# A change to a kernel

A Trainium2 kernel in Tile for eight cores. Each change is traced through the code before it is run; then its result is given, and at the end why.

## The inputs

From the reference program:

~~~python
kernel_name = 'mk_adj_preln_d2_adj_r2_426c06'
_drawn_inputs = setup_float32
def setup_float32(seed: int=0):
    np.random.seed(seed)
    _w = jnp.asarray
    def _rec_inputs():
        import jax
        import jax.numpy as jnp
        _gk = jax.random.key(0)
        x = -0.000929 + 1 * jax.random.normal(jax.random.fold_in(_gk, 1), (8192, 64), jnp.float32)
        _a = jax.random.bernoulli(jax.random.fold_in(_gk, 2), 0.000244141, (8192, 8192))
        _a = jnp.logical_or(_a, jnp.eye(8192, dtype=bool))
        _af = _a.astype(jnp.float32)
        _af = _af * jax.random.uniform(jax.random.fold_in(_gk, 3), (8192, 8192), jnp.float32, 0.05, 1)
        adj = _af
        return (x, adj)
    x, adj = _rec_inputs()
    def _L0_gnn_setup():
        import jax, jax.numpy as jnp
        import numpy as np
        HOP = 2
        N = 8192
        HIDDEN = 64
        key = jax.random.key(0)
        k1, k2, k3 = jax.random.split(key, 3)
        user_embs = jax.random.normal(k1, (N, HIDDEN), dtype=jnp.float32)
        adj = jax.random.uniform(k2, (N, N), dtype=jnp.float32)
        limit = float(np.sqrt(6.0 / (2 * HIDDEN + HIDDEN)))
        W = jax.random.uniform(k3, (HOP, 2 * HIDDEN, HIDDEN), dtype=jnp.float32, minval=-limit, maxval=limit)
        return {'user_embs': user_embs, 'adj': adj, 'W': W}
    _L0_gnn_all = _L0_gnn_setup()
    _L0_gnn_in = {k: v for k, v in _L0_gnn_all.items() if k in ('W',)}
    del _L0_gnn_all
    def _L1_gnn_setup():
        import jax, jax.numpy as jnp
        import numpy as np
        N = 8192
        NFEAT = 64
        NHID = 64
        key = jax.random.key(0)
        k1, k2, k3, k4 = jax.random.split(key, 4)
        x = jax.random.normal(k1, (N, NFEAT), dtype=jnp.float32)
        adj_matrix = jax.random.uniform(k2, (N, N), dtype=jnp.float32)
        degree_norm = jax.random.uniform(k3, (N, 1), dtype=jnp.float32)
        W = jax.random.normal(k4, (NFEAT, NHID), dtype=jnp.float32) / np.sqrt(NFEAT)
        b = jnp.zeros((NHID,), dtype=jnp.float32)
        return {'x': x, 'adj_matrix': adj_matrix, 'degree_norm': degree_norm, 'W': W, 'b': b}
    _L1_gnn_all = _L1_gnn_setup()
    _L1_gnn_in = {k: v for k, v in _L1_gnn_all.items() if k in ('W', 'b')}
    del _L1_gnn_all
    return {'x': x, 'adj': adj, 'L0_gnn_W': _L0_gnn_in['W'], 'L1_gnn_W': _L1_gnn_in['W'], 'L1_gnn_b': _L1_gnn_in['b']}
def setup_float32(seed=0):
    import zlib
    import numpy as np
    out = dict(_drawn_inputs(seed))
    spreads = {'L1_gnn_b': (0.0, 0.1)}
    factors = {}
    for name, (base, spread) in spreads.items():
        noise = np.random.default_rng([zlib.crc32(name.encode()), seed]).standard_normal(out[name].shape)
        drawn = base * np.exp(spread * noise) if base else spread * noise
        out[name] = jnp.asarray(drawn.astype(out[name].dtype))
    for name, factor in factors.items():
        out[name] = (out[name] * factor).astype(out[name].dtype)
    return out
def setup_inputs():
    return {k: jnp.asarray(v).astype(jnp.bfloat16) for k, v in setup_float32(0).items()}
~~~

## The kernel

This version passes the check below.

~~~python
import concourse.bass as bass
import concourse.tile as tile
from concourse import mybir
from concourse.masks import make_identity
BF = mybir.dt.bfloat16
FP = mybir.dt.float32
ALU = mybir.AluOpType
ACT = mybir.ActivationFunctionType
ENG = mybir.EngineType
GROUPS = [list(range(8))]
EPS = 1e-5
ZSCALE = 3.4e38
ZVAL = 1.1283791671
NSG = 3
ROUND = 12582912.0
def input_shard_spec():
    return {}
def kernel(tc, ins, outs):
    nc = tc.nc
    x, adj, W0, W1, bias = (ins[k] for k in ("x", "adj", "L0_gnn_W", "L1_gnn_W", "L1_gnn_b"))
    out = outs[0]
    pid_sp = nc.sync.partition_id()
    adj_v = adj[:, :].rearrange("(q i s) (b f) -> s b i q f", i=32, s=64, b=4)
    x_v = x[:, :].rearrange("(p s) f -> p s f", s=64)
    out_v = out[:, :].rearrange("(p r s) f -> p r s f", r=8, s=8)
    with (
        tc.sbuf_pool(name="const", bufs=1) as const,
        tc.sbuf_pool(name="big", bufs=1) as big,
        tc.sbuf_pool(name="work", bufs=2) as work,
        tc.psum_pool(name="hop", bufs=4) as hop,
        tc.psum_pool(name="misc", bufs=2) as misc,
    ):
        Y1 = const.tile([128, 8, 512], BF, name="Y1")
        Y2A = const.tile([128, 8, 192], BF, name="Y2A")
        Y2 = {i: const.tile([128, 8, 64], BF, name="Y2_%d" % i) for i in range(5, 8)}
        Y2B = const.tile([128, 8, 128], BF, name="Y2B")
        stages = [const.tile([128, 2048], BF, name="st_%d" % i) for i in range(7)]
        nst = [0]
        pieces = ((0, 1), (1, 2), (2, 4), (4, 6), (6, 8))
        H3 = [Y1[:].rearrange("p r f -> p (r f)")[:, 512 * a:512 * b].rearrange("p (r f) -> p r f", r=8)
              for a, b in pieces]
        G = [stages[i][:].rearrange("p (r f) -> p r f", r=8) for i in range(2)]
        dests = [Y1[:], Y2A[:], Y2B[:]] + [y[:] for y in Y2.values()] + H3 + G
        xo = const.tile([128, 8, 64], BF, name="xo")
        nc.sync.dma_start(out=xo[:], in_=x_v[:, bass.ds(pid_sp * 8, 8), :])
        wl = const.tile([128, 5, 64], BF, name="wl")
        for hh in range(2):
            sl = slice(64 * hh, 64 * hh + 64)
            nc.gpsimd.dma_start(out=wl[sl, 0:4, :], in_=W0[:, :, :].rearrange("k (u f) m -> f (k u) m", f=64))
            nc.gpsimd.dma_start(out=wl[sl, 4, :], in_=W1[:, :])
        brow = const.tile([1, 2, 64], BF, name="brow")
        for hh in range(2):
            nc.gpsimd.dma_start(out=brow[:, hh, :], in_=bias[None, :])
        ident = const.tile([128, 128], BF, name="ident")
        mhalf = const.tile([128, 8], FP, name="mhalf")
        nc.gpsimd.memset(mhalf[:], -0.5)
        warm = const.tile([128, 2], FP, name="warm")
        nc.scalar.activation(warm[:, 0:1], mhalf[:, 0:1], ACT.Derivative_Erf)
        make_identity(nc, ident[:])
        ones = const.tile([128, 128], BF, name="ones")
        nc.gpsimd.memset(ones[:], 1.0)
        identf = const.tile([128, 128], FP, name="identf")
        make_identity(nc, identf[:])
        selq = const.tile([128, 32], FP, name="selq")
        for b in range(4):
            nc.gpsimd.tensor_copy(selq[32 * b:32 * b + 32, :], identf[32 * b:32 * b + 32, 32 * b:32 * b + 32])
        BD = const.tile([128, 5, 128], BF, name="BD")
        nc.gpsimd.memset(BD[:], 0.0)
        for hh in range(2):
            sl = slice(64 * hh, 64 * hh + 64)
            nc.scalar.copy(BD[sl, 0:5, sl], wl[sl, :, :])
        W0T, WL = BD[:, 0, :], BD[:, 4, :]
        AT = big.tile([128, 8, 32, 256], BF, name="AT")
        AT32 = AT[:].bitcast(FP)
        with (
            tc.collective(replica_groups=GROUPS, shared_outs=dests, sems=16) as cc,
            tc.manual_schedule(engines={ENG.PE, ENG.DVE, ENG.Activation, ENG.Pool}),
        ):
            S_Y1, S_Y2, S_H3, S_G = cc.sems[0], cc.sems[1:6], cc.sems[6:11], cc.sems[11:16]
            def exchange(dst, src, sem):
                inc = cc.remote_dma_broadcast_einops(dst, src, remote_sem=sem, repeat="R p f -> S p R f")
                cc.wait_inc(sem, inc, acquire=[dst])
            def load(s, q):
                st = stages[nst[0] % 7]
                nst[0] += 1
                nc.sync.dma_start(
                    out=st[:], in_=adj_v[bass.ds(pid_sp * 8 + s, 1), :, :, q, :].rearrange("o b i f -> (o b) i f"))
                return st
            dact = const.tile([128, 4, 8], FP, name="dact")
            nc.gpsimd.memset(dact[:], 0.0)
            def transpose(st, s, q):
                nc.vector.transpose(
                    out=AT32[:, (s % 2) * 4 + s // 2, :, 32 * q:32 * q + 32],
                    in_=st[:].bitcast(FP).rearrange("p (j J) -> p J j", J=32),
                )
            dzero = const.tile([128, 4, 8], FP, name="dzero")
            nc.gpsimd.memset(dzero[:], 2048.0 * ZVAL)
            def count_zeros(st, s, q):
                sg = work.tile([128, 2048], BF, tag="sg", name="sg", bufs=NSG)
                nc.scalar.activation(sg[:], st[:], ACT.Derivative_Erf, scale=ZSCALE, accum_out=dzero[:, q, s:s + 1])
            def count_act(st, s, q):
                sg = work.tile([128, 2048], BF, tag="sg", name="sg", bufs=NSG)
                nc.scalar.activation(sg[:], st[:], ACT.Sign)
                yield
                nc.scalar.activation(sg[:], sg[:], ACT.Square, accum_out=dact[:, q, s:s + 1])
            def count_dve(st, s, q):
                nc.vector.tensor_scalar(st[:], st[:], 0.0, 0.0, ALU.not_equal, ALU.add, accum_out=dact[:, q, s:s + 1])
            def hop_block(pt, Y, lo, sp, s, start, stop, col=None):
                col = s % 2 if col is None else col
                sl = slice(64 * col, 64 * col + 64)
                for R in range(8):
                    c = 8 * R + sp
                    nc.tensor.matmul(
                        pt[:, sl], AT[:, (s % 2) * 4 + s // 2, c // 2, c % 2::2], Y[:, R, lo:lo + 64],
                        start=start and R == 0, stop=stop and R == 7, skip_group_check=True)
            pre = const.tile([128, 8, 64], FP, name="pre")
            cpad = [const.tile([128, 2, 64], BF, name="cpad_%d" % i) for i in range(2)]
            def ln_stats(src, n, dt):
                st6 = work.tile([128, n, 6], FP, tag="ln6_%d" % n, name="ln6", bufs=4 if n < 8 else 1)
                mv = work.tile([128, n, 2], FP, tag="lnmv_%d" % n, name="lnmv", bufs=4 if n < 8 else 1)
                for i in range(n):
                    nc.vector.bn_stats(st6[:, i, :], src[:, i, :])
                for i in range(n):
                    nc.vector.bn_aggr(mv[:, i, :], st6[:, i, :])
                if n == 8:
                    cen = pre
                elif n == 1:
                    cen = cpad.pop(0)
                else:
                    cen = work.tile([128, n, 64], dt, tag="lnc_%d" % n, name="lnc", bufs=3)
                for i in range(n):
                    nc.vector.tensor_scalar(cen[:, i, :], src[:, i, :], mv[:, i, 0:1], 0.0, ALU.subtract, ALU.max)
                ve = work.tile([128, n], FP, tag="lnve_%d" % n, name="lnve", bufs=4 if n < 8 else 1)
                nc.vector.tensor_scalar(ve[:], mv[:, :, 1], EPS, None, ALU.add)
                rs = work.tile([128, n], FP, tag="lnrs_%d" % n, name="lnrs", bufs=4 if n < 8 else 1)
                nc.gpsimd.tensor_tensor(rs[:], ve[:], mhalf[:, 0:n], ALU.pow)
                return cen, rs
            h0 = const.tile([128, 8, 64], BF, name="h0")
            cen0, rs0 = ln_stats(xo, 8, FP)
            sts = {(0, q): load(0, q) for q in range(4)}
            transpose(sts[0, 0], 0, 0)
            transpose(sts[0, 1], 0, 1)
            for i in range(8):
                nc.vector.tensor_scalar(h0[:, i, :], cen0[:, i, :], rs0[:, i:i + 1], None, ALU.mult)
            h0T = const.tile([128, 4, 128], BF, name="h0T")
            ps = misc.tile([128, 512], BF, tag="m", name="ps_t")
            for t in range(4):
                nc.tensor.transpose(ps[:, t * 128:(t + 1) * 128], h0[:, 2 * t:2 * t + 2, :], ident[:])
            nc.scalar.copy(h0T[:].rearrange("p a b -> p (a b)"), ps[:])
            ps = misc.tile([128, 512], FP, tag="m", name="ps_y")
            for t in range(4):
                nc.tensor.matmul(ps[:, t * 128:(t + 1) * 128], h0T[:, t, :], W0T, start=True, stop=True)
            y1 = const.tile([128, 512], BF, name="y1")
            nc.scalar.copy(y1[:], ps[:])
            exchange(Y1[:], y1[:], S_Y1)
            ps = misc.tile([128, 64], FP, tag="m", name="ps_br")
            nc.tensor.matmul(ps[:], ones[0:1, :], brow[:, 0, :], start=True, stop=True)
            brep = const.tile([128, 64], FP, name="brep")
            nc.scalar.copy(brep[:], ps[:])
            x1 = const.tile([128, 4, 128], BF, name="x1")
            nc.gpsimd.memset(x1[:], 0.0)
            for c in cpad:
                nc.gpsimd.memset(c[:], 0.0)
            x1T = const.tile([128, 4, 128], BF, name="x1T")
            nc.gpsimd.memset(x1T[:], 0.0)
            y2 = const.tile([128, 8, 64], BF, name="y2")
            pt2 = [hop.tile([128, 128], FP, tag="hop", name="hop2") for _ in range(4)]
            acc1 = []
            def hop1(s):
                t, half = s // 2, s % 2
                sl = slice(64 * half, 64 * half + 64)
                if s in (0, 3):
                    acc1.append(hop.tile([128, 192], FP, tag="h1a", name="h1a", bufs=1))
                if s < 5:
                    pt = acc1[s // 3][:, 64 * (s % 3):64 * (s % 3) + 64]
                else:
                    pt = hop.tile([128, 64], FP, tag="hop1", name="hop1", bufs=1)[:]
                nc.tensor.matmul(pt, h0T[:, t, :], BD[:, 1, sl], start=s in (0, 3, 5, 6, 7), stop=False,
                                 skip_group_check=True)
                for c in range(64):
                    R, sp = c // 8, c % 8
                    nc.tensor.matmul(
                        pt, AT[:, half * 4 + t, c // 2, c % 2::2], Y1[:, R, 64 * sp:64 * sp + 64],
                        start=False, stop=(c == 63 and s in (2, 4, 5, 6, 7)), skip_group_check=True)
                return pt
            def post_batch(lo, hi, Y, sem):
                n, t0 = hi - lo, lo // 2
                ts = range(t0, (hi + 1) // 2)
                nc.scalar.activation(x1[:].rearrange("p a b -> p (a b)")[:, 64 * lo:64 * hi],
                                     acc1[lo // 3][:, 0:64 * n], ACT.Tanh)
                ps = misc.tile([128, 256], BF, tag="m", name="ps_x1")
                for t in ts:
                    nc.tensor.transpose(ps[:, 128 * (t - t0):128 * (t - t0) + 128], x1[:, t, :], ident[:])
                yield
                nc.scalar.copy(x1T[:, t0:t0 + len(ts), :].rearrange("p a b -> p (a b)"), ps[:, 0:128 * len(ts)])
                ps = misc.tile([128, 256], FP, tag="m", name="ps_y2")
                for t in ts:
                    a, b = max(lo, 2 * t), min(hi, 2 * t + 2)
                    nc.tensor.matmul(ps[:, 64 * (a - lo):64 * (b - lo)], x1T[:, t, :],
                                     BD[:, 2, 64 * (a - 2 * t):64 * (b - 2 * t)], start=t == t0,
                                     stop=t == ts[-1], skip_group_check=True)
                ya = y2[:, lo:hi, :].rearrange("p a b -> p (a b)")
                nc.scalar.copy(ya, ps[:, 0:64 * n])
                exchange(Y[:], ya, sem)
            def post1(s, pt):
                t, half = s // 2, s % 2
                sl = slice(64 * half, 64 * half + 64)
                nc.scalar.activation(x1[:, t, sl], pt, ACT.Tanh)
                ps = misc.tile([128, 128], BF, tag="m", name="ps_x1")
                nc.tensor.transpose(ps[:], x1[:, t, :], ident[:])
                yield
                nc.scalar.copy(x1T[sl, t, :], ps[sl, :])
                ps = misc.tile([128, 64], FP, tag="m", name="ps_y2")
                nc.tensor.matmul(ps[:], x1T[:, t, :], BD[:, 2, sl], start=True, stop=True)
                nc.scalar.copy(y2[:, s, :], ps[:])
                exchange(Y2[s][:], y2[:, s, :], S_Y2[s - 3])
            def hop2(sp, s, stop=False):
                Y, lo = (Y2A, 64 * sp) if sp < 3 else (Y2B, 64 * (sp - 3)) if sp < 5 else (Y2[sp], 0)
                hop_block(pt2[s // 2], Y, lo, sp, s, sp == 0 and s % 2 == 0, stop)
            def residual2(s):
                sl = slice(64 * (s % 2), 64 * (s % 2) + 64)
                nc.tensor.matmul(pt2[s // 2][:, sl], x1T[:, s // 2, :], BD[:, 3, sl], start=False, stop=False,
                                 skip_group_check=True)
            fill = []
            def run(n=99):
                while fill and n > 0:
                    hop2(*fill.pop(0))
                    n -= 1
            late = {
                3: [(sp, s) for s in range(4) for sp in range(3)],
                4: [(sp, 4) for sp in range(3)],
                5: [(sp, 5) for sp in range(3)] + [(sp, s) for sp in (3, 4) for s in range(6)],
                6: [(sp, 6) for sp in range(5)] + [(5, s) for s in range(7)],
            }
            ZEROS = {(s, q) for s in range(4) for q in range(3)} | {(4, 0)}
            SIGNS = {(5, 1), (5, 2), (5, 3), (6, 0)}
            COUNTS = {(s, 3) for s in range(4)} | {(4, 1)}
            squares = []
            GATE = {}
            gate = const.tile([1, 1], BF, name="gate")
            pend = None
            for s in range(8):
                for q in range(4):
                    if (s, q) in GATE:
                        nc.sync.dma_start(out=gate[:], in_=y2[0:1, GATE[s, q], 0:1])
                    if (s, q) not in sts:
                        sts[s, q] = load(s, q)
                    st = sts[s, q]
                    if s > 0 or q >= 2:
                        transpose(st, s, q)
                    if (s, q) in ZEROS:
                        count_zeros(st, s, q)
                        if (s, q) in ((3, 0), (4, 0)):
                            nc.scalar.activation(warm[:, 1:2], mhalf[:, 0:1], ACT.Tanh)
                    elif (s, q) in COUNTS:
                        count_dve(st, s, q)
                    elif (s, q) == (6, 0):
                        next(squares.pop(0), None)
                    elif (s, q) in SIGNS:
                        squares.append(count_act(st, s, q))
                        next(squares[-1])
                    if (s, q) == (4, 3):
                        count_dve(sts[4, 2], 4, 2)
                    if (s, q) == (5, 1):
                        count_dve(sts[4, 3], 4, 3)
                    if (s, q) == (5, 3):
                        count_dve(sts[5, 0], 5, 0)
                    if q == 0 and pend is not None:
                        run(2)
                        next(pend)
                        run(2)
                        next(pend, None)
                        pend = None
                        if s == 6:
                            squares.append(count_act(st, s, q))
                            next(squares[-1])
                            next(squares.pop(0), None)
                        while s == 7 and squares:
                            next(squares.pop(0), None)
                    if q == 0:
                        run(4 if s == 4 else 99)
                pt = hop1(s)
                if s == 2:
                    pend = post_batch(0, 3, Y2A, S_Y2[0])
                elif s == 4:
                    pend = post_batch(3, 5, Y2B, S_Y2[1])
                elif s > 4:
                    pend = post1(s, pt)
                fill += late.get(s, [])
            for q in range(4):
                count_dve(sts[7, q], 7, q)
            hop2(6, 0)
            next(pend)
            hop2(6, 1)
            hop2(6, 2)
            for _ in pend:
                pass
            assert not squares
            for s in range(3, 7):
                hop2(6, s)
            for s in range(8):
                residual2(s)
            hop2(0, 7)
            xn = const.tile([128, 8, 64], FP, name="xn")
            zz = const.tile([128, 8, 64], BF, name="zz")
            base = const.tile([128, 8, 64], FP, name="base")
            x2s = y1[:].rearrange("p (a b) -> p a b", a=8)
            def x2_tanh(a, b):
                c = 64 * (a % 2)
                nc.scalar.activation(x2s[:, a:b, :].rearrange("p a b -> p (a b)"),
                                     pt2[a // 2][:, c:c + 64 * (b - a)], ACT.Tanh)
            def x2_stats(a, b):
                nc.vector.tensor_tensor(xn[:, a:b, :], x2s[:, a:b, :], xo[:, a:b, :], ALU.add)
                return ln_stats(xn[:, a:b, :], b - a, BF)
            def z_block(k, cen, rs):
                a, b = pieces[k]
                n = 64 * (b - a)
                pc = hop.tile([128, 128], BF, tag="hop1", name="ps_c", bufs=1)
                nc.tensor.transpose(pc[:], cen[:].rearrange("p a b -> p (a b)"), ident[:])
                cT = work.tile([128, 128], BF, tag="cT", name="cT")
                nc.scalar.copy(cT[:], pc[:])
                yield
                ps = misc.tile([128, 128], FP, tag="m", name="ps_z")
                nc.tensor.matmul(ps[:, 0:n], cT[:], WL[:, 0:n], start=True, stop=True)
                for z in range(b - a):
                    nc.scalar.mul(zz[:, a + z, :], ps[:, 64 * z:64 * z + 64], rs[:, z:z + 1])
                exchange(H3[k], zz[:, a:b, :].rearrange("p a b -> p (a b)"), S_H3[k])
                yield
                for z in range(b - a):
                    nc.scalar.mul(base[:, a + z, :], ps[:, 64 * z:64 * z + 64], rs[:, z:z + 1])
            pt3 = []
            def hop3(sp, s, stop=False):
                k = next(i for i, (a, b) in enumerate(pieces) if a <= sp < b)
                hop_block(pt3[s % 4], H3[k], 64 * (sp - pieces[k][0]), sp, s, sp == 0 and s < 4, stop, s // 4)
            def hop3_rest(s):
                for sp in range(3, 8):
                    hop3(sp, s, stop=(sp == 7 and s >= 4))
            hop2(7, 0)
            x2_tanh(0, 1)
            hop2(1, 7)
            hop2(2, 7)
            hop2(7, 1, stop=True)
            x2_tanh(1, 2)
            z0 = z_block(0, *x2_stats(0, 1))
            hop2(3, 7)
            hop2(4, 7)
            next(z0)
            hop2(7, 2)
            hop2(7, 3, stop=True)
            x2_tanh(2, 4)
            next(z0)
            z1 = z_block(1, *x2_stats(1, 2))
            hop2(5, 7)
            next(z1)
            next(z0, None)
            hop2(7, 4)
            hop2(7, 5, stop=True)
            x2_tanh(4, 6)
            next(z1)
            z2 = z_block(2, *x2_stats(2, 4))
            hop2(6, 7)
            hop2(7, 6)
            next(z2)
            next(z1, None)
            hop2(7, 7, stop=True)
            x2_tanh(6, 8)
            pt3.extend(hop.tile([128, 128], FP, tag="hop", name="hop3") for _ in range(4))
            hop3(0, 0)
            next(z2)
            z3 = z_block(3, *x2_stats(4, 6))
            z4 = z_block(4, *x2_stats(6, 8))
            hop3(0, 1)
            hop3(0, 2)
            next(z3)
            next(z2, None)
            hop3(0, 3)
            hop3(0, 4)
            next(z3)
            hop3(0, 5)
            hop3(0, 6)
            next(z4)
            next(z3, None)
            hop3(0, 7)
            hop3(1, 0)
            next(z4)
            next(z4, None)
            for q in range(1, 4):
                count_dve(sts[6, q], 6, q)
            rnd = work.tile([128, 4, 8], FP, tag="rnd", name="rnd", bufs=1)
            nc.vector.tensor_scalar(rnd[:], dzero[:], 1.0 / ZVAL, ROUND, ALU.mult, ALU.add)
            nc.vector.tensor_scalar(rnd[:], rnd[:], -1.0, ROUND + 2048.0, ALU.mult, ALU.add)
            nc.vector.tensor_tensor(dact[:], dact[:], rnd[:], ALU.add)
            nc.vector.tensor_tensor(base[:], base[:], brep[:].unsqueeze(1).to_broadcast([128, 8, 64]), ALU.add)
            for s in range(1, 8):
                hop3(1, s)
            for s in range(7):
                hop3(2, s)
            hop3(2, 7)
            dn = misc.tile([128, 8], FP, tag="m", name="ps_dn")
            for q in range(4):
                nc.tensor.matmul(dn[32 * q:32 * q + 32, :], selq[:], dact[:, q, :],
                                 start=True, stop=True, skip_group_check=True)
            for sp in range(3, 6):
                hop3(sp, 0)
            hop3(6, 0)
            hop3(7, 0)
            dnat = const.tile([128, 8], FP, name="dnat")
            nc.vector.tensor_scalar(dnat[:], dn[:], 1.0, None, ALU.max)
            nc.gpsimd.tensor_tensor(dnat[:], dnat[:], mhalf[:], ALU.pow)
            nc.vector.tensor_scalar(dnat[:], dnat[:], -1.0, None, ALU.mult)
            og = const.tile([128, 8, 64], BF, name="og")
            for t in range(4):
                for s in (2 * t, 2 * t + 1):
                    if s > 0:
                        hop3_rest(s)
                    col = 64 * (s // 4)
                    nc.vector.scalar_tensor_tensor(
                        pre[:, s, :], pt3[s % 4][:, col:col + 64], dnat[:, s:s + 1], base[:, s, :], ALU.mult, ALU.add)
                    nc.vector.scalar_tensor_tensor(og[:, s, :], pre[:, s, :], 0.0, xn[:, s, :], ALU.max, ALU.add)
                    if t == 3:
                        lo = 64 * (s - 4)
                        exchange(G[1][:, :, lo:lo + 64], og[:, s, :], S_G[s - 3])
                if t < 3:
                    exchange(G[t // 2][:, :, 128 * (t % 2):128 * (t % 2) + 128],
                             og[:, 2 * t:2 * t + 2, :].rearrange("p a b -> p (a b)"), S_G[t])
                if t % 2 == 1:
                    nc.sync.dma_start(
                        out=out_v[:, :, 2 * t - 2:2 * t + 2, :].rearrange("p r s f -> p r (s f)"), in_=G[t // 2])
~~~

## The check

Each version is built for the chip and then run in the instruction-level simulator with its race detector on. The run must end, and the outputs must be finite and agree with the reference within bounds. A version can fail by a data race, a semaphore race, a deadlock, NaN or inf, wrong values, a read of memory that it has not written, or a refusal by the build. The simulator fills memory that was never written with NaN and refuses most reads of bytes that still belong to an earlier tile. Tile gives a tile its slot at its first write; tiles of one tag take their slots in the order in which the code first writes them, while other ready work may be reordered; a deadlock over slots is found when the kernel is built.

## Change 1, to the kernel above

~~~diff
--- before.py
+++ after.py
@@ -11,7 +11,7 @@
 EPS = 1e-5
 ZSCALE = 3.4e38
 ZVAL = 1.1283791671
-NSG = 3
+NSG = 5
 ROUND = 12582912.0
 def input_shard_spec():
     return {}
@@ -96,10 +96,10 @@
             dzero = const.tile([128, 4, 8], FP, name="dzero")
             nc.gpsimd.memset(dzero[:], 2048.0 * ZVAL)
             def count_zeros(st, s, q):
-                sg = work.tile([128, 2048], BF, tag="sg", name="sg", bufs=NSG)
+                sg = work.tile([128, 2048], mybir.dt.int8, tag="sg", name="sg", bufs=NSG)
                 nc.scalar.activation(sg[:], st[:], ACT.Derivative_Erf, scale=ZSCALE, accum_out=dzero[:, q, s:s + 1])
             def count_act(st, s, q):
-                sg = work.tile([128, 2048], BF, tag="sg", name="sg", bufs=NSG)
+                sg = work.tile([128, 2048], mybir.dt.int8, tag="sg", name="sg", bufs=NSG)
                 nc.scalar.activation(sg[:], st[:], ACT.Sign)
                 yield
                 nc.scalar.activation(sg[:], sg[:], ACT.Square, accum_out=dact[:, q, s:s + 1])
@@ -233,16 +233,12 @@
                 6: [(sp, 6) for sp in range(5)] + [(5, s) for s in range(7)],
             }
             ZEROS = {(s, q) for s in range(4) for q in range(3)} | {(4, 0)}
-            SIGNS = {(5, 1), (5, 2), (5, 3), (6, 0)}
+            SIGNS = {(5, 1), (5, 2), (5, 3)}
             COUNTS = {(s, 3) for s in range(4)} | {(4, 1)}
             squares = []
-            GATE = {}
-            gate = const.tile([1, 1], BF, name="gate")
             pend = None
             for s in range(8):
                 for q in range(4):
-                    if (s, q) in GATE:
-                        nc.sync.dma_start(out=gate[:], in_=y2[0:1, GATE[s, q], 0:1])
                     if (s, q) not in sts:
                         sts[s, q] = load(s, q)
                     st = sts[s, q]
@@ -254,8 +250,6 @@
                             nc.scalar.activation(warm[:, 1:2], mhalf[:, 0:1], ACT.Tanh)
                     elif (s, q) in COUNTS:
                         count_dve(st, s, q)
-                    elif (s, q) == (6, 0):
-                        next(squares.pop(0), None)
                     elif (s, q) in SIGNS:
                         squares.append(count_act(st, s, q))
                         next(squares[-1])
@@ -274,6 +268,7 @@
                         if s == 6:
                             squares.append(count_act(st, s, q))
                             next(squares[-1])
+                            next(squares.pop(0), None)
                             next(squares.pop(0), None)
                         while s == 7 and squares:
                             next(squares.pop(0), None)
~~~

### Trace

1. Hunks, in order.
   - `NSG = 3` becomes 5: the `bufs` of pool tag `sg` in `work`.
   - `count_zeros` and `count_act`: `sg` goes from BF to `mybir.dt.int8`, shape [128, 2048] kept. Touches the output of Derivative_Erf and of Sign, and the input and output of Square.
   - `SIGNS` loses (6, 0). `GATE`, the `gate` tile and the `if (s, q) in GATE` DMA go.
   - The branch `elif (s, q) == (6, 0): next(squares.pop(0), None)` goes.
   - A second `next(squares.pop(0), None)` is added in the `s == 6` part of the pend block.
   No semaphore and no PSUM tile is named in any hunk.

2. Space for `sg`. Before, 3 slots x 2048 x 2 bytes = 12288 bytes per partition. Now 5 x 2048 x 1 = 10240. Both tile() calls of the tag carry the same dtype, so the slot is 2048 bytes. The pool shrinks by 2048 bytes, and the `gate` tile is gone too.

3. Does Derivative_Erf into int8 spoil the count of zeros? `count_zeros` computes with `scale=ZSCALE`: an input 0 gives f(0) = 1.1283791671. A non-zero entry, at least about 0.05 and at most 1, becomes 1.7e37 to 3.4e38, finite in fp32, and gives 0. The stored byte is 1 or 0, but nobody reads `sg` after `count_zeros`; only `accum_out=dzero[...]` is used, and dzero is FP. If the accumulator summed stored bytes, a row of 2047 zeros would give 2047, and 2047 / 1.12838 is about 1814, which makes the count wrong by over 200. The Trainium skill, on the activation tables page, says that the accumulator output adds the fp32 results along the free dimension, so the sum is 2047 x 1.12838 whatever the output dtype. The `rnd` lines then divide by ZVAL, round, and take 2048 minus it: 1. The narrow output does not enter the number.

4. Do Sign and Square survive int8? Adjacency entries are 0 or in (0, 1], so Sign gives 0 or 1, each exact in int8. `nc.scalar.activation(sg[:], sg[:], ACT.Square, accum_out=dact[:, q, s:s + 1])` reads those bytes as integers 0 and 1, computes in fp32, and adds 0 or 1. The sum, at most 2048, is exact in fp32. Input and output share address, dtype and step, so element i overwrites only element i.

5. Is int8 legal there? The operands are SBUF. The element alignment rule lets a 1-byte dtype start anywhere; the 4-byte write rule concerns PSUM only and no `sg` lies in PSUM. The accumulators stay fp32 tiles, so no narrow accumulation is introduced. 2048 elements along the free dimension is unchanged.

6. Generators by hand. `count_act` runs Sign on the first next, Square on the second, which ends it.
   - (5,1): append, Sign; squares = [51]. (5,2): [51, 52]. (5,3): [51, 52, 53].
   - (6,0): not in ZEROS, COUNTS or SIGNS, and the old elif is absent, so nothing happens there. Then q == 0 and `pend` is post1(5, pt), set after hop1(5) by `elif s > 4`, so the block runs: append count_act(st, 6, 0) and its Sign, [51, 52, 53, 60]. Two pops run Square 51 and Square 52, leaving [53, 60].
   - (7,0): pend is post1(6), the while loop runs Square 53 and 60, leaving [].
   `assert not squares` holds. Each of the four Squares runs once.

7. Had (6,0) stayed in SIGNS without the elif, it would be counted twice; its removal closes that. Coverage of the 32 blocks: ZEROS has 13 (s 0..3, q 0..2, and (4,0)); COUNTS has 5; (4,2), (4,3), (5,0) go to DVE by name; (5,1), (5,2), (5,3), (6,0) to Sign/Square; (6,1..3) and (7,0..3) to DVE at the end. 13 + 5 + 3 + 4 + 3 + 4 = 32. No dact element has two writers besides the Pool memset at the start.

8. Can the slots of `sg` deadlock? Sign 60 is now issued on ACT before Square 51. With the old three slots, tiles 51, 52, 53 would hold all of them and Sign 60 would wait on a Square behind it in the in-order queue: a cycle. Five slots: 13 zero tiles use slots 0,1,2,3,4,0,...; the thirteenth (4,0) takes slot 2. Then 51 takes 3, 52 takes 4, 53 takes 0, 60 takes 1. Slot 1's previous tile is the twelfth, (3,2), finished on ACT long before. At most four are live at once, below `NSG = 5`, so no wait on a later instruction arises.

9. Are stage buffers reused too early or too late? Load index is 4s + q, slot index mod 7. (6,0) is 24, slot 3, next used by 31 = (7,3). Its readers are the transpose and Sign 60, both issued before load (7,3), so Tile's dependency orders them. (5,1) is 21, slot 0, next used by 28 = (7,0); its readers are the transpose and Sign 51. Square reads only `sg`, so moving Square 51 later holds no stage and blocks no load. Load (6,0) itself waits for (4,1) at 17, whose transpose and count_dve are already issued on DVE. No cycle.

10. What does the moved Square cross on ACT? Formerly Square 51 stood before the post1(5) work; now it follows Tanh, the x1T copy and the y2 copy, and comes after `exchange(Y2[5][:], ...)`. Those use x1, x1T, y2 and `hop` and `misc` PSUM; Square uses sg and dact. Nothing in post1 waits for dact. Its first reader is the `tensor_tensor(dact[:], dact[:], rnd[:], ALU.add)` on DVE, far later, and Tile draws that cross-engine dependency. Sign 60 lies between, but writes no accumulator, and each Square names its own `accum_out`.

11. Removed gate: GATE was empty, so the DMA was never emitted and no increment or wait goes with it. No remaining line names `gate` or `GATE`. The `G` views of stages 0 and 1 are still read last by count_dve of (7,0) and (7,1), which precede x2_stats on DVE and hence every H3 exchange of this core; that order is untouched.

12. Weighing. Two places could have failed: the accumulator after a narrow output, closed by the fp32 sum taken into `dzero`, and four live `sg` tiles, closed by `NSG = 5`. The riskiest new access is Sign 60's write into an `sg` slot ahead of Square 51, and the slot count closes it. The residual doubt is an unseen builder rule on int8 activation output. The forecast is that the version will pass.

Verdict before the run: it passes the check (chance of passing: 91 in 100).

### Result

The version passed the check.

## Why change 1 passed

A near version deadlocked:

~~~text
concourse.bass_interp.DeadlockException: Deadlock detected!
Tile sg_910 (needed by I-911, InstActivation from kernel.py::103) is waiting for a slot of tag 'sg' (without tag= or offset=, a tile's tag is its name) of pool 'work' (bufs=3); all of that tag's slots are held by sg_789, sg_794, sg_798.
If the tiles on a line above must be live at the same time, raise bufs= for their tag or give some of them another tag.
Core 0, ins I-912, InstActivation from kernel.py::105 deadlocked waiting for instruction I-911, InstActivation from kernel.py::103 to start in instruction I-912
[cut]
~~~

From that version to this one:

~~~diff
--- before.py
+++ after.py
@@ -12,5 +12,5 @@
 ZSCALE = 3.4e38
 ZVAL = 1.1283791671
-NSG = 3
+NSG = 5
 ROUND = 12582912.0
 def input_shard_spec():
~~~

The likeliest break was the slot count of tag `sg`. The Squares of (5,1), (5,2) and (5,3) are still unissued when `squares.append(count_act(st, s, q))` at s == 6 issues the Sign of (6,0), because the early `next(squares.pop(0), None)` under `elif (s, q) == (6, 0)` is gone. So four `sg` tiles are live together: three whose Square is pending, and the new one. `NSG = 5` gives each a slot, with one to spare.

The near version differs only in `NSG = 3`. Its message says that sg_910, needed by I-911, waits for a slot of `sg` (bufs=3) held by sg_789, sg_794 and sg_798, and that I-912 waits for I-911 to start. By the code the three holders are the (5,1) to (5,3) tiles, the only earlier ones with a Square still to come; I-911 is the Sign of (6,0) and I-912 the Square of (5,1). Their Squares free them, but stand behind I-911 on ScalarE, whose queue is strict FIFO (PSUM page), under `tc.manual_schedule` naming `ENG.Activation`. That is a cycle found in building. The kernel before the change lived with three slots because its elif ran one Square before that Sign.

The other risk was `mybir.dt.int8`. Nothing reads the Derivative_Erf bytes, Sign yields 0 or 1, and `accum_out` is an fp32 tile; the activation tables page says that the accumulator adds fp32 results. The chip was not run.

The trace in hindsight. The forecast was right. Step 8 decided it: four live tiles against five slots, and it named beforehand the three-slot cycle that the near version's message shows. Step 6's list order recounts correctly, as do 10240 bytes in step 2 and the 32 blocks in step 7. One sentence is too strong: step 7 says that no dact element has a second writer besides the memset, yet `nc.vector.tensor_tensor(dact[:], dact[:], rnd[:], ALU.add)` rewrites every element at the end, in place and after the counts, so nothing turned on it. The slot numbers in step 8 assume that slots are taken in rotation, which no printed line shows; the count of four live tiles does not need it. The result settles, for build and simulator, the residual doubt about int8 activation output; step 5 rested on that unseen builder rule in part. It settles nothing about int8 activation on the chip, not run.

To carry over. When a change moves a generator's second half later on an in-order engine, count the tiles of its tag that are live before the first release and compare that with `bufs`; when it narrows a scratch output, check that the sum is taken in fp32 and who reads the narrow bytes.
